# A change to a kernel

A Trainium2 kernel in raw Bass. Each change is traced through the code before it is run; then its result is given, and at the end why.

## The inputs

From the reference program:

~~~python
kernel_name = 'mk_decoder_postln_d1_seqx_r4_bc3cd4'
~~~

The reference program's inputs, by name, type and shape:

~~~text
x: float32 [4, 512, 512]
fside_BxS2xS2_0: float32 [4, 512, 512]
ctx_1024: float32 [4, 512, 256]
L0_attn_Wq: float32 [512, 512]
L0_attn_Wk: float32 [512, 512]
L0_attn_Wv: float32 [512, 512]
L0_attn_Wo: float32 [512, 512]
L0_attn_rms_w: float32 [512]
L0_ffn_gate_up_packed: int32 [2816, 64]
L0_ffn_gate_up_scales: float16 [4, 2816]
L0_ffn_down_packed: int32 [512, 176]
L0_ffn_down_scales: float16 [11, 512]
~~~

## The kernel

This version passes the check below. Parts that the changes do not touch are left out, as marked.

~~~python
from contextlib import ExitStack
import numpy as np
import concourse.bass as bass
from concourse import mybir
ALU = mybir.AluOpType
ACT = mybir.ActivationFunctionType
AX = mybir.AxisListType
F32 = mybir.dt.float32
F32R = mybir.dt.float32r
F16 = mybir.dt.float16
BF16 = mybir.dt.bfloat16
U16 = mybir.dt.uint16
P = 128
B, T, E = 4, 512, 512
NC = T // P
NK = E // P
H, D = 16, 32
HG = P // D
NG = H // HG
ROT = D // 4
RMS_EPS = 1e-5
LN_EPS = 1e-5
TABLE = {}
_at = 0
for _name, _width in (("ident", P), ("cos", NC * ROT), ("sin", NC * ROT), ("k_decay", H), ("chunk_decay", NG),
                      ("block_mask", P), ("ones", P), ("q_decay", NG * P)):
# ... lines 27 to 29 left out
def constant_tables():
    f32, f64 = np.float32, np.float64
    linspace = np.linspace(0.0, 1.0, ROT, dtype=f32)
    freq = (f64(f32(1.0 / 1024.0)) ** linspace.astype(f64)).astype(f32)
    theta = (np.arange(T, dtype=f32)[:, None] * freq[None, :]).astype(f32).astype(f64)
    start = 2.0 ** (-2.0 ** (-(np.log2(H) - 3)))
    slopes = np.array([start * start ** i for i in range(H)], dtype=f32)
# ... lines 37 to 39 left out
    def put(name, a):
        lo, hi = TABLE[name]
        table[:, lo:hi] = a.reshape(P, hi - lo)
    put("ident", np.eye(P))
    put("ones", np.ones((P, P)))
    put("cos", np.cos(theta).reshape(NC, P, ROT).transpose(1, 0, 2))
    put("sin", np.sin(theta).reshape(NC, P, ROT).transpose(1, 0, 2))
    put("k_decay", r[None, :] ** (P - 1.0 - pos[:, None]))
    head_of = np.arange(NG)[None, :] * HG + (np.arange(P) // D)[:, None]
    put("chunk_decay", r[head_of] ** P)
    put("q_decay", r[head_of][:, :, None] ** (pos[None, None, :] + 1.0))
    put("block_mask", (np.arange(P)[:, None] // D == np.arange(P)[None, :] // D).astype(f32))
    diff = pos[None, :] - pos[:, None]
    causal = np.where(diff >= 0, diff, 0.0)
    heads = np.arange(NG)[None, :] * HG + np.arange(HG)[:, None]
    masks = np.where(diff[:, None, None, :] >= 0, r[heads][None, :, :, None] ** causal[:, None, None, :], 0.0)
    return table, masks.astype(f32).reshape(P, H * P)
def token_moments(nc, dve, stats, mv, mom_done, i, var_done):
    even_mean, even_m2, odd_mean, odd_m2 = (stats[:, :, n] for n in (1, 2, 4, 5))
    nc.vector.tensor_tensor(mv[:, 2, :], even_mean, odd_mean, ALU.add).then_inc(mom_done, 1)
    nc.vector.tensor_tensor(mv[:, 3, :], even_mean, odd_mean, ALU.subtract).then_inc(mom_done, 1)
    nc.vector.tensor_tensor(mv[:, 4, :], even_m2, odd_m2, ALU.add).then_inc(mom_done, 1)
    dve.wait_ge(mom_done, i * 4 + 3)
    nc.vector.tensor_scalar(mv[:, 0, :], mv[:, 2, :], 0.5, None, ALU.mult)
    nc.vector.tensor_tensor(mv[:, 3, :], mv[:, 3, :], mv[:, 3, :], ALU.mult).then_inc(mom_done, 1)
    dve.wait_ge(mom_done, i * 4 + 4)
    nc.vector.scalar_tensor_tensor(mv[:, 1, :], mv[:, 3, :], E / 4.0, mv[:, 4, :], ALU.mult, ALU.add)\
        .then_inc(var_done, 1)
I = 1408
NI = I // P
GU_TILES = 2 * NI
WORD = 8
HALF = T // 2
KH = HALF // P
QMAX = 127.0
# ... lines 75 to 80 stand in the diff
            return ctx.enter_context(nc.sbuf_tensor(name, shape, dt))
# ... lines 82 to 290 stand in the diff
                passes = [p for lh, ll, rh, rl in terms for p in ((lh, rl), (lh, rh), (ll, rh))]
# ... lines 292 to 379 stand in the diff
    quads = [(t, min(QUAD, GU_TILES - t)) for t in range(0, GU_TILES, QUAD)]
    GW, DW = E // WORD, I // WORD
    with ExitStack() as ctx:
        def sb(name, shape, dt=F32):
            return ctx.enter_context(nc.sbuf_tensor(name, shape, dt))
        gu_words = sb("gu_words", [P, GU_TILES, 2 * GW], U16)
        dn_words = sb("dn_words", [P, NK, 2 * DW], U16)
        magnitude = sb("magnitude", [P, 2 * NK * DW], U16)
        sign = sb("sign", [P, 2 * NK * DW], U16)
        gu_vals = sb("gu_vals", [P, 2, QUAD, E], U16)
        dn_vals = sb("dn_vals", [P, NK, I], U16)
        gu_scale = sb("gu_scale", [P, NK, 2 * I], F16)
        dn_scale = sb("dn_scale", [P, NI, E], F16)
        ident32 = sb("w_ident32", [P, P])
        ident = sb("w_ident", [P, P], F16)
        w_full = sb("w_full", [P, 3, QUAD * P])
        ps = [ctx.enter_context(nc.psum_tensor(f"wps{n}", [P, 512], F32)) for n in range(8)]
        gu_in, dn_in, sc_in, id_in = sem("gu_in"), sem("dn_in"), sem("sc_in"), sem("id_in")
        id_ready, bits_done, vals_done = sem("id_ready"), sem("bits_done"), sem("vals_done")
        wT_ps, w_scaled, w_hi_done, w_lo_done = sem("wT_ps"), sem("w_scaled"), sem("w_hi_done"), sem("w_lo_done")
        DOWN = len(quads)
        pieces = []
        for q, (t0, n) in enumerate(quads):
# ... lines 403 to 410 left out
        def _(sp):
            sp.dma_start(gu_words[:, :, :], gate_up_packed.rearrange("(t p) w -> p t w", p=P).bitcast(U16)).then_inc(gu_in, 16)
            sp.dma_start(dn_words[:, :, :], down_packed.rearrange("(t p) w -> p t w", p=P).bitcast(U16)).then_inc(dn_in, 16)
        @block.scalar
        def _(act):
            act.dma_start(ident32[:, :], table[:, TABLE["ident"][0]:TABLE["ident"][1]]).then_inc(id_in, 16)
            act.dma_start(gu_scale[:, :, :], gate_up_scales.rearrange("g o -> (g o)").unsqueeze(0)
                          .broadcast_to([P, NK * 2 * I]).rearrange("p (g o) -> p g o", g=NK)).then_inc(sc_in, 16)
            act.dma_start(dn_scale[:, :, :], down_scales.rearrange("g o -> (g o)").unsqueeze(0)
                          .broadcast_to([P, NI * E]).rearrange("p (g o) -> p g o", g=NI)).then_inc(sc_in, 16)
            act.wait_ge(id_in, 16)
            nc.scalar.activation(ident[:, :], ident32[:, :], ACT.Copy).then_inc(id_ready, 1)
            for m, (_, _, n, (hi, _, _), k, col) in enumerate(pieces):
                act.wait_ge(w_scaled, m + 1)
                nc.scalar.activation(hi[:, k, col:col + n * P], w_full[:, m % 3, 0:n * P], ACT.Copy)\
                    .then_inc(w_hi_done, 1)
        @block.gpsimd
        def _(pool):
            for m, (_, _, n, (hi, lo, _), k, col) in enumerate(pieces):
                pool.wait_ge(w_hi_done, m + 1)
                nc.gpsimd.tensor_tensor(lo[:, k, col:col + n * P], w_full[:, m % 3, 0:n * P],
                                        hi[:, k, col:col + n * P].bitcast(F32), ALU.subtract).then_inc(w_lo_done, 1)
            pool.wait_ge(w_lo_done, len(pieces))
        @block.vector
        def _(dve):
# ... lines 436 to 458 left out
            def scale_piece(m):
                _, _, n, (_, _, scale), k, col = pieces[m]
# ... lines 461 to 463 left out
                nc.vector.scalar_tensor_tensor(w_full[:, m % 3, 0:n * P], as_f16(ps[m % 8][:, 0:n * P // 2]), 2.0 ** 14,
# ... lines 465 to 481 left out
        def _(pe):
            pe.wait_ge(id_ready, 1)
            for m, (q, k, n, _, _, _) in enumerate(pieces):
# ... lines 485 to 487 left out
                for t in range(n):
                    vals = dn_vals[:, t, k * P:(k + 1) * P] if q == DOWN else gu_vals[:, q % 2, t, k * P:(k + 1) * P]
                    last = nc.tensor.transpose(as_f16(ps[m % 8][:, t * P // 2:(t + 1) * P // 2]), as_f16(vals), ident[:, :])
                last.then_inc(wT_ps, 1)
# ... lines 492 to 498 left out
def expert_ffn_phase(nc, sem, x1, expert_w, expert_v, table, wgu_hi, wgu_lo, wdn_hi, wdn_lo, x2,
                     out):
    assert len(EXPERT_USES) % 2 == 0
    with ExitStack() as ctx:
        def sb(name, shape, dt=F32):
            return ctx.enter_context(nc.sbuf_tensor(name, shape, dt))
        tab = sb("e_tab", [P, 2, P])
        ident, ones = tab[:, 0, :], tab[:, 1, :]
# ... lines 507 to 519 left out
        stats = sb("e_stats", [P, NC, 6])
        mv = sb("e_mv", [P, 5, NC])
# ... lines 522 to 528 left out
        ps = [ctx.enter_context(nc.psum_tensor(f"eps{n}", [P, 512], F32)) for n in range(8)]
        tab_in, x1_in, w_in, v_in = sem("e_tab_in"), sem("x1_in"), sem("w_in"), sem("v_in")
        biases_set = sem("biases_set")
        full = [sem("bank6_full"), sem("bank7_full")]
        drained = [sem("bank6_drained"), sem("bank7_drained")]
# ... lines 534 to 543 left out
        h_hi_done, h_lo_done, down_read, y_ps = sem("h_hi_done"), sem("h_lo_done"), sem("down_read"), sem("f_y_ps")
# ... lines 545 to 551 left out
        w_v = expert_w.rearrange("b (c p) e -> b p c e", p=P)
        v_v = expert_v.rearrange("b (c p) e -> b p c e", p=P)
        def bank(use):
            return ps[6 + EXPERT_USES.index(use) % 2]
        def wait_full(eng, b, use):
            n = EXPERT_USES.index(use)
            eng.wait_ge(full[n % 2], b * USES + n // 2 + 1)
        def wait_drained(eng, b, use):
            n = EXPERT_USES.index(use)
            eng.wait_ge(drained[n % 2], b * USES + n // 2 + 1)
# ... lines 562 to 573 left out
        def drain_sem(use):
            return drained[EXPERT_USES.index(use) % 2]
        block = ctx.enter_context(nc.Block())
        @block.sync
        def _(sp):
            sp.dma_start(ident, table[:, TABLE["ident"][0]:TABLE["ident"][1]]).then_inc(tab_in, 16)
            sp.dma_start(ones, table[:, TABLE["ones"][0]:TABLE["ones"][1]]).then_inc(tab_in, 16)
            for b in range(B):
                if b > 0:
                    wait_full(sp, b - 1, f"vq{KH - 1}")
                sp.dma_start(w[:, :, :], w_v[b]).then_inc(w_in, 16)
                if b > 0:
                    sp.wait_ge(x2_done, b * NC)
                    sp.dma_start(x2_v[b - 1], xb[:, :, :]).then_inc(x2_stored, 16)
                    sp.wait_ge(x2_stored, b * 16)
                    sp.wait_ge(x2T_ps, b * NK)
                sp.dma_start(xb[:, :, :], x1_v[b]).then_inc(x1_in, 16)
                if b > 1:
                    sp.wait_ge(out_done, (b - 1) * NC)
                    sp.dma_start(out_v[b - 2], xc[:, :, :]).then_inc(out_stored, 16)
# ... lines 594 to 609 left out
        def _(act):
# ... lines 611 to 615 left out
            def to_integers(b, layer, weights):
                src = (v if layer else w) if weights else act_s
# ... lines 618 to 621 left out
                for c in range(NC):
                    nc.scalar.activation(src[:, c, 0:width], src[:, c, 0:width], ACT.Identity, bias=plus_round,
                                         scale=inv[:, c:c + 1]).then_inc(rounded, 1)
# ... lines 625 to 650 left out
            def ln_root(b):
# ... lines 652 to 677 left out
            def rms_root(b):
# ... lines 679 to 706 left out
        def _(dve):
# ... lines 708 to 743 left out
            def scale_columns(b, use, src, width):
                wait_full(dve, b, use)
                for c in range(NC):
                    step = nc.vector.tensor_tensor(act_s[:, c, 0:width] if use[0] in "xa" else src[:, c, 0:width],
# ... lines 748 to 756 left out
            def clip(b, layer, weights):
                src = (v if layer else w) if weights else act_s
# ... lines 759 to 812 left out
            def residual(b):
                wait_drained(dve, b, "v_scale")
                for c in range(NC):
# ... lines 816 to 821 left out
                    step = nc.vector.bn_stats(stats[:, c, :], xb[:, c, :])
# ... lines 823 to 839 left out
            def split_x2T(b):
                for k in range(NK):
                    dve.wait_ge(x2T_hi_done, b * NK + k + 1)
                    step = nc.vector.tensor_tensor(x2T_lo[:, k, :], ps[4 + k][:, :], x2T_hi[:, k, :].bitcast(F32),
# ... lines 844 to 888 left out
        def _(pe):
            pe.wait_ge(tab_in, 32)
            def start_use(b, use):
                n = EXPERT_USES.index(use)
                if not isinstance(b, int) or b * USES + n // 2 > 0:
                    pe.wait_ge(drained[n % 2], b * USES + n // 2)
                return full[n % 2]
            def transpose_columns(b, use, src, width):
                filled = start_use(b, use)
                for k in range(width // P):
                    last = nc.tensor.transpose(bank(use)[:, k * P:(k + 1) * P], src[:, k * P:(k + 1) * P], ident)
                last.then_inc(filled, 1)
            def rows_of(b, use, kt, count):
                filled = start_use(b, use)
                pe.wait_ge(diag_done, b * 6 + count)
                for k in range(kt):
                    last = nc.tensor.matmul(bank(use)[:, k * P:(k + 1) * P], ones, diag[:, (count + 1) % 2, k, :], start=True, stop=True)
                last.then_inc(filled, 1)
            def quantised(b, prefix, src, kt, count):
                for k in range(kt):
                    filled = start_use(b, f"{prefix}{k}")
                    for c in range(NC):
                        if k == 0:
                            pe.wait_ge(clipped, (b * 4 + count) * 2 + c // 2 + 1)
                        last = nc.tensor.transpose(bank(f"{prefix}{k}")[:, c * P:(c + 1) * P],
# ... lines 914 to 1015 left out
def build(nc, a, x1, x2, out):
    with ExitStack() as ctx:
        def sem(name):
            return ctx.enter_context(nc.semaphore(name))
# ... lines 1020 to 1035 left out
    table, masks = constant_tables()
# ... lines 1037 to 1048 left out
~~~

## The check

Each version is built for the chip and then run in the instruction-level simulator with its race detector on. The run must end, and the outputs must be finite and agree with the reference within bounds. A version can fail by a data race, a semaphore race, a deadlock, NaN or inf, wrong values, a read of memory that it has not written, or a refusal by the build. The simulator fills memory that was never written with NaN and refuses most reads of bytes that still belong to an earlier tile.

## Change 1, to the kernel above

~~~diff
--- before.py
+++ after.py
@@ -75,6 +75,17 @@
 Q_EPS = 1e-6
 FFN_EPS = 1e-6
 ROUND = 1.5 * 2.0 ** 23
+ATTENTION_USES = {
+    0: [(u, c) for c in range(NC) for u in ("q", "v")],
+    1: [("k", c) for c in range(NC)],
+    2: [(f"s{j}", c) for c in range(NC) for j in range(0, HG, 2)],
+    3: [(f"s{j}", c) for c in range(NC) for j in range(1, HG, 2)],
+    4: [("xT", c) for c in range(NC)],
+    5: [(u, c) for c in range(NC) for u in ("qT", "y")],
+    6: [(u, c) for c in range(NC) for u in ("kT", "kv", "ss") if u != "kv" or c < NC - 1],
+    7: [("attn", c) for c in range(NC)],
+}
+ATTENTION_USE = {use: (n, at) for n, uses in ATTENTION_USES.items() for at, use in enumerate(uses)}
 def attention_phase(nc, sem, x, w_q, w_k, w_v, w_o, rms_w, table, masks, x1):
     with ExitStack() as ctx:
         def sb(name, shape, dt=F32):
@@ -82,209 +93,262 @@
         tab = sb("tab", [P, TABLE_W])
         mask = sb("mask", [P, HG, NG, P])
         rms_col = sb("rms_col", [P, NK])
-        wqkv_hi = sb("wqkv_hi", [P, NK, 3 * E], F32R)
-        wqkv_lo = sb("wqkv_lo", [P, NK, 3 * E], F32R)
+        wqkv_hi = sb("wqkv_hi", [P, 3, NK, E], F32R)
+        wqkv_lo = sb("wqkv_lo", [P, 3, NK, E], F32R)
         wo_hi = sb("wo_hi", [P, NK, E], F32R)
         wo_lo = sb("wo_lo", [P, NK, E], F32R)
+        raw = sb("raw", [P, 4, NK, E])
         x_in = sb("x_in", [P, NC, E])
         z = sb("z", [P, NC, E])
-        feat_hi = sb("feat_hi", [P, NK, T], F32R)
-        feat_lo = sb("feat_lo", [P, NK, T], F32R)
-        qkv = sb("qkv", [P, NC, 3 * E])
-        kd = sb("kd", [P, NC - 1, E])
+        xT_hi = sb("xT_hi", [P, 2, NK, P], F32R)
+        xT_lo = sb("xT_lo", [P, 2, NK, P], F32R)
+        qkv = sb("qkv", [P, 2, 3 * E])
+        kd = sb("kd", [P, 2, E])
         rot = sb("rot", [P, 4, 2 * H, ROT])
-        qT = sb("qT", [P, NC, NG, P])
-        kT = sb("kT", [P, NC, NG, P])
-        qdT = sb("qdT", [P, NC, NG, P])
-        masked = sb("masked", [P, 2, HG, NG, P])
+        qT_hi, qT_lo, kT_hi, kT_lo = (sb(name, [P, NG, P], F32R) for name in ("qT_hi", "qT_lo", "kT_hi", "kT_lo"))
+        qdT = sb("qdT", [P, NG, P])
+        masked = sb("masked", [P, HG, NG, P])
         kv_new = sb("kv_new", [P, NG, P])
         kv_old = sb("kv_old", [P, NG, P])
         kv = sb("kv", [P, 2, NG, P])
-        sq = sb("sq", [P, NC, NG, P])
-        rms = sb("rms", [P, 3, NC])
+        o_hi = sb("o_hi", [P, NG, P], F32R)
+        o_lo = sb("o_lo", [P, NG, P], F32R)
+        sq = sb("sq", [P, NG, P])
+        rms = sb("rms", [P, 2, NC])
         stats = sb("stats", [P, NC, 6])
         mv = sb("mv", [P, 5, NC])
         ln = sb("ln", [P, 2, NC])
         eps = sb("eps", [P, 1])
         ps = [ctx.enter_context(nc.psum_tensor(f"ps{n}", [P, 512], F32)) for n in range(8)]
-        wqkv_raw = qkv
-        wo_raw = masked[:, 0].rearrange("p j g c -> p (j g c)").rearrange("p (k n) -> p k n", k=NK)
         def const(name):
             return tab[:, TABLE[name][0]:TABLE[name][1]]
         ident = const("ident")
-        tab_in, mask_in, wqkv_in, wo_in = sem("tab_in"), sem("mask_in"), sem("wqkv_in"), sem("wo_in")
+        tab_in, mask_in, w_in, wo_in = sem("tab_in"), sem("mask_in"), [sem(f"w{n}_in") for n in "qkv"], sem("wo_in")
         x_loaded, res_loaded, x1_stored = sem("x_loaded"), sem("res_loaded"), sem("x1_stored")
+        x_first = sem("x_first")
         eps_set, wo_scaled = sem("eps_set"), sem("wo_scaled")
         w_hi, w_ready = sem("w_hi"), sem("w_ready")
-        xT_ps, feat_hi_x, feat_lo_x = sem("xT_ps"), sem("feat_hi_x"), sem("feat_lo_x")
-        proj_ps, proj_out = sem("proj_ps"), sem("proj_out")
+        full = [sem(f"ps{n}_full") for n in range(8)]
+        drained = [sem(f"ps{n}_drained") for n in range(8)]
+        xT_hi_done, xT_lo_done = sem("xT_hi_done"), sem("xT_lo_done")
         rot_a, rot_done, kd_done = sem("rot_a"), sem("rot_done"), sem("kd_done")
-        qkT_ps, qkT_out, qd_done = sem("qkT_ps"), sem("qkT_out"), sem("qd_done")
-        score_ps, masked_done = sem("score_ps"), sem("masked_done")
-        kv_ps, kv_masked, kv_decayed, kv_done = sem("kv_ps"), sem("kv_masked"), sem("kv_decayed"), sem("kv_done")
-        attn_ps, attn_hi, attn_sq, attn_lo = sem("attn_ps"), sem("attn_hi"), sem("attn_sq"), sem("attn_lo")
-        ss_ps, rms_root, rms_inv = sem("ss_ps"), sem("rms_root"), sem("rms_inv")
-        y_ps, z_done, stat_done, var_done = sem("y_ps"), sem("z_done"), sem("stat_done"), sem("var_done")
+        qT_hi_done, kT_hi_done, qT_lo_done = sem("qT_hi_done"), sem("kT_hi_done"), sem("qT_lo_done")
+        kv_masked, kv_decayed, kv_done = sem("kv_masked"), sem("kv_decayed"), sem("kv_done")
+        attn_sq, rms_inv = sem("attn_sq"), sem("rms_inv")
+        stat_done, var_done = sem("stat_done"), sem("var_done")
         mom_done = sem("mom_done")
         ln_root, ln_inv, x1_done = sem("ln_root"), sem("ln_inv"), sem("x1_done")
         x_v = x.rearrange("b (c p) e -> b p c e", p=P)
         x1_v = x1.rearrange("b (c p) e -> b p c e", p=P)
-        proj_bank = [4, 5, 6, 7]
+        def bank(u, c):
+            return ps[ATTENTION_USE[u, c][0]]
+        def in_groups(u, c):
+            return bank(u, c)[:, :].rearrange("p (g t) -> p g t", g=NG)
+        def wait_full(eng, b, u, c):
+            n, at = ATTENTION_USE[u, c]
+            eng.wait_ge(full[n], b * len(ATTENTION_USES[n]) + at + 1)
+        def wait_drained(eng, b, u, c):
+            n, at = ATTENTION_USE[u, c]
+            eng.wait_ge(drained[n], b * len(ATTENTION_USES[n]) + at + 2)
+        def drain_sem(u, c):
+            return drained[ATTENTION_USE[u, c][0]]
+        def later(i, c, last):
+            if c < NC:
+                return [(i, c)]
+            return [] if last else [(i + 1, c - NC)]
         block = ctx.enter_context(nc.Block())
         @block.sync
         def _(sp):
+            sp.dma_start(x_in[:, 0, :], x_v[0][:, 0, :]).then_inc(x_first, 16)
             sp.dma_start(tab[:, :], table).then_inc(tab_in, 16)
-            sp.dma_start(x_in[:, :, :], x_v[0]).then_inc(x_loaded, 16)
+            sp.dma_start(raw[:, 1], w_k.rearrange("(k p) n -> p k n", p=P)).then_inc(w_in[1], 16)
+            sp.dma_start(x_in[:, 1:NC, :], x_v[0][:, 1:NC, :]).then_inc(x_loaded, 16)
+            sp.dma_start(mask[:, :, :, :], masks.rearrange("p (j g c) -> p j g c", j=HG, g=NG)).then_inc(mask_in, 16)
             for b in range(B):
                 sp.dma_start(z[:, :, :], x_v[b]).then_inc(res_loaded, 16)
                 if b + 1 < B:
-                    sp.wait_ge(xT_ps, (b + 1) * NK)
+                    wait_full(sp, b, "xT", NC - 1)
                     sp.dma_start(x_in[:, :, :], x_v[b + 1]).then_inc(x_loaded, 16)
                 sp.wait_ge(x1_done, (b + 1) * NC)
                 sp.dma_start(x1_v[b], z[:, :, :]).then_inc(x1_stored, 16)
                 sp.wait_ge(x1_stored, (b + 1) * 16)
         @block.scalar
         def _(act):
-            for n, w in enumerate((w_q, w_k, w_v)):
-                act.dma_start(wqkv_raw[:, :, n * E:(n + 1) * E], w.rearrange("(k p) n -> p k n", p=P)).then_inc(wqkv_in, 16)
-            act.dma_start(wo_raw, w_o.rearrange("(k p) n -> p k n", p=P)).then_inc(wo_in, 16)
-            act.dma_start(rms_col[:, :], rms_w.rearrange("(k p) -> p k", p=P), allow_slow_non_contiguous=True).then_inc(wo_in, 16)
-            act.dma_start(mask[:, :, :, :], masks.rearrange("p (j g c) -> p j g c", j=HG, g=NG)).then_inc(mask_in, 16)
-            act.wait_ge(wqkv_in, 48)
-            for k in range(NK):
-                nc.scalar.activation(wqkv_hi[:, k, :], wqkv_raw[:, k, :], ACT.Copy).then_inc(w_hi, 1)
-            act.wait_ge(wo_scaled, NK)
-            for k in range(NK):
-                nc.scalar.activation(wo_hi[:, k, :], wo_raw[:, k, :], ACT.Copy).then_inc(w_hi, 1)
+            act.dma_start(raw[:, 0], w_q.rearrange("(k p) n -> p k n", p=P)).then_inc(w_in[0], 16)
+            act.dma_start(raw[:, 2], w_v.rearrange("(k p) n -> p k n", p=P)).then_inc(w_in[2], 16)
+            act.dma_start(raw[:, 3], w_o.rearrange("(k p) n -> p k n", p=P)).then_inc(wo_in, 16)
+            act.dma_start(rms_col[:, :], rms_w.rearrange("(k p) -> p k", p=P), allow_slow_non_contiguous=True)\
+                .then_inc(wo_in, 16)
+            def weight_hi(n):
+                for k in range(NK):
+                    if n < 3:
+                        act.wait_ge(w_in[n], 16)
+                    else:
+                        act.wait_ge(wo_scaled, k + 1)
+                    dst = wqkv_hi[:, n, k, :] if n < 3 else wo_hi[:, k, :]
+                    nc.scalar.activation(dst, raw[:, n, k, :], ACT.Copy).then_inc(w_hi, 1)
+            def x_hi(b, c):
+                wait_full(act, b, "xT", c)
+                nc.scalar.activation(xT_hi[:, c % 2], in_groups("xT", c), ACT.Copy).then_inc(xT_hi_done, 1)
+            def projected(b, c, p):
+                u = "qkv"[p]
+                wait_full(act, b, u, c)
+                nc.scalar.activation(qkv[:, c % 2, p * E:(p + 1) * E], bank(u, c)[:, :], ACT.Copy)\
+                    .then_inc(drain_sem(u, c), 1)
+            def chunk(i, c, last):
+                ahead, ahead_2 = later(i, c + 1, last), later(i, c + 2, last)
+                for u, dst, done in (("qT", qT_hi, qT_hi_done), ("kT", kT_hi, kT_hi_done)):
+                    wait_full(act, i, u, c)
+                    nc.scalar.activation(dst[:, :, :], in_groups(u, c), ACT.Copy).then_inc(done, 1)
+                for b, n in ahead:
+                    projected(b, n, 0)
+                    projected(b, n, 1)
+                wait_full(act, i, "attn", c)
+                nc.scalar.activation(o_hi[:, :, :], in_groups("attn", c), ACT.Copy)
+                nc.scalar.activation(sq[:, :, :], in_groups("attn", c), ACT.Square).then_inc(attn_sq, 1)
+                for b, n in ahead:
+                    projected(b, n, 2)
+                for b, n in ahead_2:
+                    x_hi(b, n)
+                wait_full(act, i, "ss", c)
+                nc.scalar.activation(rms[:, 0, c:c + 1], bank("ss", c)[:, 0:1], ACT.Sqrt, bias=eps[:, 0:1],
+                                     scale=1.0 / E).then_inc(drain_sem("ss", c), 1)
+                if c == NC - 1:
+                    act.wait_ge(var_done, i + 1)
+                    nc.scalar.activation(ln[:, 0, :], mv[:, 1, :], ACT.Sqrt, bias=eps[:, 0:1],
+                                         scale=1.0 / E).then_inc(ln_root, 1)
+            x_hi(0, 0)
+            weight_hi(0)
+            weight_hi(1)
+            weight_hi(2)
+            x_hi(0, 1)
+            for p in range(3):
+                projected(0, 0, p)
+            weight_hi(3)
             act.wait_ge(eps_set, 1)
-            with act.Fori(0, B) as i:
-                for k in range(NK):
-                    act.wait_ge(xT_ps, i * NK + k + 1)
-                    nc.scalar.activation(feat_hi[:, k, :], ps[k][:, :], ACT.Copy).then_inc(feat_hi_x, 1)
-                for c in range(NC):
-                    for p in range(3):
-                        n = 3 * c + p
-                        act.wait_ge(proj_ps, i * 3 * NC + n + 1)
-                        if n == 0:
-                            act.wait_ge(w_ready, 2 * NK)
-                        nc.scalar.activation(qkv[:, c, p * E:(p + 1) * E], ps[proj_bank[n % 4]][:, :],
-                                             ACT.Copy).then_inc(proj_out, 1)
-                for c in range(NC):
-                    for p, dst in enumerate((qT, kT)):
-                        n = 2 * c + p
-                        act.wait_ge(qkT_ps, i * 2 * NC + n + 1)
-                        nc.scalar.activation(dst[:, c].rearrange("p g t -> p (g t)"), ps[proj_bank[n % 4]][:, :],
-                                             ACT.Copy).then_inc(qkT_out, 1)
-                for c in range(NC):
-                    act.wait_ge(attn_ps, i * NC + c + 1)
-                    src = ps[5 + c % 2][:, :].rearrange("p (g t) -> p g t", g=NG)
-                    nc.scalar.activation(feat_hi[:, :, c * P:(c + 1) * P], src, ACT.Copy).then_inc(attn_hi, 1)
-                    nc.scalar.activation(sq[:, c], src, ACT.Square).then_inc(attn_sq, 1)
-                act.wait_ge(ss_ps, i + 1)
-                nc.scalar.activation(rms[:, 0, :], ps[7][:, 0:NC], ACT.Sqrt, bias=eps[:, 0:1],
-                                     scale=1.0 / E).then_inc(rms_root, 1)
-                act.wait_ge(var_done, i + 1)
-                nc.scalar.activation(ln[:, 0, :], mv[:, 1, :], ACT.Sqrt, bias=eps[:, 0:1],
-                                     scale=1.0 / E).then_inc(ln_root, 1)
+            with act.Fori(0, B - 1) as i:
+                for c in range(NC):
+                    chunk(i, c, False)
+            for c in range(NC):
+                chunk(B - 1, c, True)
         @block.gpsimd
         def _(pool):
-            pool.wait_ge(tab_in, 16)
-            with pool.Fori(0, B) as i:
-                for c in range(NC):
-                    pool.wait_ge(proj_out, i * 3 * NC + 3 * c + 2)
-                    qk = qkv[:, c, 0:2 * E].rearrange("p (h d) -> p h d", d=D)
-                    x1v, x2v = qk[:, :, 0:ROT], qk[:, :, D // 2:D // 2 + ROT]
-                    cos = const("cos")[:, c * ROT:(c + 1) * ROT].unsqueeze(1).broadcast_to([P, 2 * H, ROT])
-                    sin = const("sin")[:, c * ROT:(c + 1) * ROT].unsqueeze(1).broadcast_to([P, 2 * H, ROT])
-                    for n, (v, f) in enumerate(((x1v, cos), (x2v, sin), (x2v, cos), (x1v, sin))):
-                        nc.gpsimd.tensor_tensor(rot[:, n], v, f, ALU.mult).then_inc(rot_a, 1)
-                    pool.wait_ge(rot_a, i * 4 * NC + 4 * (c + 1))
-                    nc.gpsimd.tensor_tensor(x1v, rot[:, 0], rot[:, 1], ALU.add).then_inc(rot_done, 1)
-                    nc.gpsimd.tensor_tensor(x2v, rot[:, 2], rot[:, 3], ALU.subtract).then_inc(rot_done, 1)
-                    pool.wait_ge(rot_done, i * 2 * NC + 2 * (c + 1))
-                    if c < NC - 1:
-                        decay = const("k_decay").unsqueeze(2).broadcast_to([P, H, D])
-                        nc.gpsimd.tensor_tensor(kd[:, c].rearrange("p (h d) -> p h d", d=D),
-                                                qkv[:, c, E:2 * E].rearrange("p (h d) -> p h d", d=D), decay,
-                                                ALU.mult).then_inc(kd_done, 1)
-                for c in range(1, NC - 1):
+            def rotate(b, c):
+                wait_drained(pool, b, "q", c)
+                wait_drained(pool, b, "k", c)
+                qk = qkv[:, c % 2, 0:2 * E].rearrange("p (h d) -> p h d", d=D)
+                x1v, x2v = qk[:, :, 0:ROT], qk[:, :, D // 2:D // 2 + ROT]
+                cos = const("cos")[:, c * ROT:(c + 1) * ROT].unsqueeze(1).broadcast_to([P, 2 * H, ROT])
+                sin = const("sin")[:, c * ROT:(c + 1) * ROT].unsqueeze(1).broadcast_to([P, 2 * H, ROT])
+                for n, (v, f) in enumerate(((x1v, cos), (x2v, sin), (x2v, cos), (x1v, sin))):
+                    nc.gpsimd.tensor_tensor(rot[:, n], v, f, ALU.mult).then_inc(rot_a, 1)
+                pool.wait_ge(rot_a, b * 4 * NC + 4 * (c + 1))
+                nc.gpsimd.tensor_tensor(x1v, rot[:, 0], rot[:, 1], ALU.add).then_inc(rot_done, 1)
+                nc.gpsimd.tensor_tensor(x2v, rot[:, 2], rot[:, 3], ALU.subtract).then_inc(rot_done, 1)
+                pool.wait_ge(rot_done, b * 2 * NC + 2 * (c + 1))
+                if c < NC - 1:
+                    decay = const("k_decay").unsqueeze(2).broadcast_to([P, H, D])
+                    nc.gpsimd.tensor_tensor(kd[:, c % 2].rearrange("p (h d) -> p h d", d=D),
+                                            qkv[:, c % 2, E:2 * E].rearrange("p (h d) -> p h d", d=D), decay,
+                                            ALU.mult).then_inc(kd_done, 1)
+            def chunk(i, c, last):
+                if 1 <= c < NC - 1:
                     pool.wait_ge(kv_done, i * (NC - 1) + c)
                     nc.gpsimd.tensor_tensor(kv_old[:, :, :], kv[:, (c - 1) % 2],
                                             const("chunk_decay").unsqueeze(2).broadcast_to([P, NG, P]),
                                             ALU.mult).then_inc(kv_decayed, 1)
+                for b, n in later(i, c + 1, last):
+                    rotate(b, n)
+            pool.wait_ge(tab_in, 16)
+            rotate(0, 0)
+            with pool.Fori(0, B - 1) as i:
+                for c in range(NC):
+                    chunk(i, c, False)
+            for c in range(NC):
+                chunk(B - 1, c, True)
         @block.vector
         def _(dve):
-            dve.sem_inc(z_done, 1)
+            for n in range(8):
+                dve.sem_inc(drained[n], 1)
             nc.vector.memset(eps[:, :], RMS_EPS).then_inc(eps_set, 1)
+            def weight_lo(n):
+                for k in range(NK):
+                    dve.wait_ge(w_hi, n * NK + k + 1)
+                    hi, lo = (wqkv_hi[:, n, k, :], wqkv_lo[:, n, k, :]) if n < 3 else (wo_hi[:, k, :], wo_lo[:, k, :])
+                    nc.vector.tensor_tensor(lo, raw[:, n, k, :], hi.bitcast(F32), ALU.subtract).then_inc(w_ready, 1)
+            def x_lo(b, c):
+                dve.wait_ge(xT_hi_done, b * NC + c + 1)
+                nc.vector.tensor_tensor(xT_lo[:, c % 2], in_groups("xT", c), xT_hi[:, c % 2].bitcast(F32),
+                                        ALU.subtract).then_inc(drain_sem("xT", c), 1)
+            def chunk(i, c, last):
+                dve.wait_ge(qT_hi_done, i * NC + c + 1)
+                step = nc.vector.tensor_tensor(qT_lo[:, :, :], in_groups("qT", c), qT_hi[:, :, :].bitcast(F32),
+                                               ALU.subtract)
+                if c > 0:
+                    step = nc.vector.tensor_tensor(qdT[:, :, :], in_groups("qT", c),
+                                                   const("q_decay").rearrange("p (g t) -> p g t", g=NG), ALU.mult)
+                step.then_inc(drain_sem("qT", c), 1)
+                dve.wait_ge(kT_hi_done, i * NC + c + 1)
+                nc.vector.tensor_tensor(kT_lo[:, :, :], in_groups("kT", c), kT_hi[:, :, :].bitcast(F32),
+                                        ALU.subtract).then_inc(drain_sem("kT", c), 1)
+                for j in range(HG):
+                    wait_full(dve, i, f"s{j}", c)
+                    nc.vector.tensor_tensor(masked[:, j], in_groups(f"s{j}", c), mask[:, j], ALU.mult)\
+                        .then_inc(drain_sem(f"s{j}", c), 1)
+                if c < NC - 1:
+                    wait_full(dve, i, "kv", c)
+                    dst = kv[:, 0] if c == 0 else kv_new
+                    nc.vector.tensor_tensor(dst[:, :, :], in_groups("kv", c),
+                                            const("block_mask").unsqueeze(1).broadcast_to([P, NG, P]),
+                                            ALU.mult).then_inc(drain_sem("kv", c), 1)
+                    if c == 0:
+                        dve.sem_inc(kv_done, 1)
+                    else:
+                        wait_drained(dve, i, "kv", c)
+                        dve.wait_ge(kv_decayed, i * (NC - 2) + c)
+                        nc.vector.tensor_tensor(kv[:, c % 2], kv_new[:, :, :], kv_old[:, :, :],
+                                                ALU.add).then_inc(kv_done, 1)
+                dve.wait_ge(attn_sq, i * NC + c + 1)
+                nc.vector.tensor_tensor(o_lo[:, :, :], in_groups("attn", c), o_hi[:, :, :].bitcast(F32),
+                                        ALU.subtract).then_inc(drain_sem("attn", c), 1)
+                for b, n in later(i, c + 2, last):
+                    x_lo(b, n)
+                wait_drained(dve, i, "ss", c)
+                nc.vector.reciprocal(rms[:, 1, c:c + 1], rms[:, 0, c:c + 1]).then_inc(rms_inv, 1)
+                dve.wait_ge(rms_inv, i * NC + c + 1)
+                if c == 0:
+                    dve.wait_ge(res_loaded, (i + 1) * 16)
+                wait_full(dve, i, "y", c)
+                nc.vector.scalar_tensor_tensor(z[:, c, :], bank("y", c)[:, :], rms[:, 1, c:c + 1], z[:, c, :],
+                                               ALU.mult, ALU.add).then_inc(drain_sem("y", c), 1)
+                wait_drained(dve, i, "y", c)
+                nc.vector.bn_stats(stats[:, c, :], z[:, c, :]).then_inc(stat_done, 1)
+                if c == NC - 1:
+                    dve.wait_ge(stat_done, (i + 1) * NC)
+                    token_moments(nc, dve, stats, mv, mom_done, i, var_done)
+                    dve.wait_ge(ln_root, i + 1)
+                    nc.vector.reciprocal(ln[:, 1, :], ln[:, 0, :]).then_inc(ln_inv, 1)
+                    dve.wait_ge(ln_inv, i + 1)
+                    for n in range(NC):
+                        nc.vector.tensor_scalar(z[:, n, :], z[:, n, :], mv[:, 0, n:n + 1], ln[:, 1, n:n + 1],
+                                                ALU.subtract, ALU.mult).then_inc(x1_done, 1)
+            x_lo(0, 0)
+            weight_lo(0)
+            weight_lo(1)
+            weight_lo(2)
+            x_lo(0, 1)
+            dve.wait_ge(wo_in, 32)
             for k in range(NK):
-                dve.wait_ge(wo_in, 32)
-                nc.vector.tensor_scalar(wo_raw[:, k, :], wo_raw[:, k, :], rms_col[:, k:k + 1], None,
+                nc.vector.tensor_scalar(raw[:, 3, k, :], raw[:, 3, k, :], rms_col[:, k:k + 1], None,
                                         ALU.mult).then_inc(wo_scaled, 1)
-            for k in range(NK):
-                dve.wait_ge(w_hi, k + 1)
-                nc.vector.tensor_tensor(wqkv_lo[:, k, :], wqkv_raw[:, k, :], wqkv_hi[:, k, :].bitcast(F32),
-                                        ALU.subtract).then_inc(w_ready, 1)
-            for k in range(NK):
-                dve.wait_ge(w_hi, NK + k + 1)
-                nc.vector.tensor_tensor(wo_lo[:, k, :], wo_raw[:, k, :], wo_hi[:, k, :].bitcast(F32),
-                                        ALU.subtract).then_inc(w_ready, 1)
+            weight_lo(3)
             dve.wait_ge(tab_in, 16)
             dve.wait_ge(mask_in, 16)
-            with dve.Fori(0, B) as i:
-                for k in range(NK):
-                    dve.wait_ge(feat_hi_x, i * NK + k + 1)
-                    nc.vector.tensor_tensor(feat_lo[:, k, :], ps[k][:, :], feat_hi[:, k, :].bitcast(F32),
-                                            ALU.subtract).then_inc(feat_lo_x, 1)
-                for c in range(1, NC):
-                    dve.wait_ge(qkT_out, i * 2 * NC + 2 * c + 1)
-                    nc.vector.tensor_tensor(qdT[:, c], qT[:, c],
-                                            const("q_decay").rearrange("p (g t) -> p g t", g=NG),
-                                            ALU.mult).then_inc(qd_done, 1)
-                def mask_scores(c):
-                    for j in range(HG):
-                        dve.wait_ge(score_ps, i * NC + c + 1)
-                        nc.vector.tensor_tensor(masked[:, c % 2, j], ps[j][:, :].rearrange("p (g t) -> p g t", g=NG),
-                                                mask[:, j], ALU.mult).then_inc(masked_done, 1)
-                mask_scores(0)
-                for c in range(NC):
-                    if c < NC - 1:
-                        dve.wait_ge(kv_ps, i * (NC - 1) + c + 1)
-                        dst = kv[:, 0] if c == 0 else kv_new
-                        step = nc.vector.tensor_tensor(dst[:, :, :], ps[4][:, :].rearrange("p (g t) -> p g t", g=NG),
-                                                       const("block_mask").unsqueeze(1).broadcast_to([P, NG, P]),
-                                                       ALU.mult)
-                        if c == 0:
-                            step.then_inc(kv_done, 1)
-                        else:
-                            step.then_inc(kv_masked, 1)
-                            dve.wait_ge(kv_masked, i * (NC - 2) + c)
-                            dve.wait_ge(kv_decayed, i * (NC - 2) + c)
-                            nc.vector.tensor_tensor(kv[:, c % 2], kv_new[:, :, :], kv_old[:, :, :],
-                                                    ALU.add).then_inc(kv_done, 1)
-                        mask_scores(c + 1)
-                    dve.wait_ge(attn_sq, i * NC + c + 1)
-                    nc.vector.tensor_tensor(feat_lo[:, :, c * P:(c + 1) * P],
-                                            ps[5 + c % 2][:, :].rearrange("p (g t) -> p g t", g=NG),
-                                            feat_hi[:, :, c * P:(c + 1) * P].bitcast(F32),
-                                            ALU.subtract).then_inc(attn_lo, 1)
-                dve.wait_ge(rms_root, i + 1)
-                nc.vector.reciprocal(rms[:, 1, :], rms[:, 0, :]).then_inc(rms_inv, 1)
-                dve.wait_ge(rms_inv, i + 1)
-                dve.wait_ge(res_loaded, (i + 1) * 16)
-                for c in range(NC):
-                    dve.wait_ge(y_ps, i * NC + c + 1)
-                    nc.vector.scalar_tensor_tensor(z[:, c, :], ps[c][:, :], rms[:, 1, c:c + 1], z[:, c, :],
-                                                   ALU.mult, ALU.add).then_inc(z_done, 1)
-                    dve.wait_ge(z_done, i * NC + c + 2)
-                    nc.vector.bn_stats(stats[:, c, :], z[:, c, :]).then_inc(stat_done, 1)
-                dve.wait_ge(stat_done, (i + 1) * NC)
-                token_moments(nc, dve, stats, mv, mom_done, i, var_done)
-                dve.wait_ge(ln_root, i + 1)
-                nc.vector.reciprocal(ln[:, 1, :], ln[:, 0, :]).then_inc(ln_inv, 1)
-                dve.wait_ge(ln_inv, i + 1)
-                for c in range(NC):
-                    nc.vector.tensor_scalar(z[:, c, :], z[:, c, :], mv[:, 0, c:c + 1], ln[:, 1, c:c + 1],
-                                            ALU.subtract, ALU.mult).then_inc(x1_done, 1)
+            with dve.Fori(0, B - 1) as i:
+                for c in range(NC):
+                    chunk(i, c, False)
+            for c in range(NC):
+                chunk(B - 1, c, True)
         @block.tensor
         def _(pe):
             def product(out, terms):
@@ -292,88 +356,100 @@
                 for n, (lhs, rhs) in enumerate(passes):
                     last = nc.tensor.matmul(out, lhs, rhs, start=(n == 0), stop=(n == len(passes) - 1))
                 return last
+            def start_use(b, u, c):
+                n, at = ATTENTION_USE[u, c]
+                pe.wait_ge(drained[n], b * len(ATTENTION_USES[n]) + at + 1)
+                return full[n]
+            def transpose_x(b, c):
+                filled = start_use(b, "xT", c)
+                for k in range(NK):
+                    last = nc.tensor.transpose(bank("xT", c)[:, k * P:(k + 1) * P], x_in[:, c, k * P:(k + 1) * P],
+                                               ident)
+                last.then_inc(filled, 1)
+            def project(b, c, p):
+                u = "qkv"[p]
+                filled = start_use(b, u, c)
+                wait_drained(pe, b, "xT", c)
+                product(bank(u, c)[:, :], [(xT_hi[:, c % 2, k, :], xT_lo[:, c % 2, k, :], wqkv_hi[:, p, k, :],
+                                            wqkv_lo[:, p, k, :]) for k in range(NK)]).then_inc(filled, 1)
+            def chunk(i, c, last):
+                ahead, ahead_2 = later(i, c + 1, last), later(i, c + 2, last)
+                pe.wait_ge(rot_done, i * 2 * NC + 2 * (c + 1))
+                for p, u in enumerate(("qT", "kT")):
+                    filled = start_use(i, u, c)
+                    for g in range(NG):
+                        step = nc.tensor.transpose(bank(u, c)[:, g * P:(g + 1) * P],
+                                                   qkv[:, c % 2, p * E + g * P:p * E + (g + 1) * P], ident)
+                    step.then_inc(filled, 1)
+                for b, n in ahead:
+                    project(b, n, 0)
+                wait_drained(pe, i, "qT", c)
+                wait_drained(pe, i, "kT", c)
+                for j in range(HG):
+                    filled = start_use(i, f"s{j}", c)
+                    rows = slice(j * D, (j + 1) * D)
+                    for g in range(NG):
+                        step = product(bank(f"s{j}", c)[:, g * P:(g + 1) * P],
+                                       [(kT_hi[rows, g, :], kT_lo[rows, g, :], qT_hi[rows, g, :], qT_lo[rows, g, :])])
+                    step.then_inc(filled, 1)
+                for b, n in ahead:
+                    project(b, n, 1)
+                wait_drained(pe, i, "v", c)
+                if c < NC - 1:
+                    pe.wait_ge(kd_done, i * (NC - 1) + c + 1)
+                    filled = start_use(i, "kv", c)
+                    for g in range(NG):
+                        step = nc.tensor.matmul(bank("kv", c)[:, g * P:(g + 1) * P], kd[:, c % 2, g * P:(g + 1) * P],
+                                                qkv[:, c % 2, 2 * E + g * P:2 * E + (g + 1) * P], start=True, stop=True)
+                    step.then_inc(filled, 1)
+                filled = start_use(i, "attn", c)
+                out = bank("attn", c)
+                if c > 0:
+                    pe.wait_ge(kv_done, i * (NC - 1) + c)
+                    for g in range(NG):
+                        nc.tensor.matmul(out[:, g * P:(g + 1) * P], kv[:, (c - 1) % 2, g, :], qdT[:, g, :],
+                                         start=(g == 0), stop=False, skip_group_check=True)
+                wait_drained(pe, i, f"s{HG - 2}", c)
+                wait_drained(pe, i, f"s{HG - 1}", c)
+                for g in range(NG):
+                    for j in range(HG):
+                        h = g * HG + j
+                        step = nc.tensor.matmul(out[j * D:(j + 1) * D, g * P:(g + 1) * P],
+                                                qkv[:, c % 2, 2 * E + h * D:2 * E + (h + 1) * D],
+                                                masked[:, j, g, :], start=(c == 0 and g == 0), stop=True,
+                                                skip_group_check=True)
+                step.then_inc(filled, 1)
+                for b, n in ahead:
+                    project(b, n, 2)
+                for b, n in ahead_2:
+                    if n == 0:
+                        pe.wait_ge(x_loaded, (b + 1) * 16)
+                    transpose_x(b, n)
+                pe.wait_ge(attn_sq, i * NC + c + 1)
+                filled = start_use(i, "ss", c)
+                for g in range(NG):
+                    step = nc.tensor.matmul(bank("ss", c)[:, 0:1], sq[:, g, :], const("ones")[:, 0:1],
+                                            start=(g == 0), stop=(g == NG - 1))
+                step.then_inc(filled, 1)
+                wait_drained(pe, i, "attn", c)
+                filled = start_use(i, "y", c)
+                product(bank("y", c)[:, :], [(o_hi[:, k, :], o_lo[:, k, :], wo_hi[:, k, :], wo_lo[:, k, :])
+                                             for k in range(NK)]).then_inc(filled, 1)
             pe.wait_ge(tab_in, 16)
-            with pe.Fori(0, B) as i:
-                pe.wait_ge(x_loaded, (i + 1) * 16)
-                pe.wait_ge(z_done, i * NC + 1)
-                for k in range(NK):
-                    for c in range(NC):
-                        last = nc.tensor.transpose(ps[k][:, c * P:(c + 1) * P], x_in[:, c, k * P:(k + 1) * P], ident)
-                    last.then_inc(xT_ps, 1)
-                pe.wait_ge(w_ready, 2 * NK)
-                pe.wait_ge(feat_lo_x, (i + 1) * NK)
-                for c in range(NC):
-                    for p in range(3):
-                        n = 3 * c + p
-                        if n >= 4:
-                            pe.wait_ge(proj_out, i * 3 * NC + n - 3)
-                        cols, out_cols = slice(c * P, (c + 1) * P), slice(p * E, (p + 1) * E)
-                        product(ps[proj_bank[n % 4]][:, :],
-                                [(feat_hi[:, k, cols], feat_lo[:, k, cols], wqkv_hi[:, k, out_cols],
-                                  wqkv_lo[:, k, out_cols]) for k in range(NK)]).then_inc(proj_ps, 1)
-                for c in range(NC):
-                    pe.wait_ge(rot_done, i * 2 * NC + 2 * (c + 1))
-                    for p in range(2):
-                        n = 2 * c + p
-                        if c < 2:
-                            pe.wait_ge(proj_out, (i + 1) * 3 * NC)
-                        else:
-                            pe.wait_ge(qkT_out, i * 2 * NC + n - 3)
-                        for g in range(NG):
-                            last = nc.tensor.transpose(ps[proj_bank[n % 4]][:, g * P:(g + 1) * P],
-                                                       qkv[:, c, p * E + g * P:p * E + (g + 1) * P], ident)
-                        last.then_inc(qkT_ps, 1)
-                def scores(c):
-                    if c > 0:
-                        pe.wait_ge(masked_done, (i * NC + c) * HG)
-                    for g in range(NG):
-                        for j in range(HG):
-                            rows = slice(j * D, (j + 1) * D)
-                            last = nc.tensor.matmul(ps[j][:, g * P:(g + 1) * P], kT[rows, c, g, :], qT[rows, c, g, :],
-                                                    start=True, stop=True)
-                    last.then_inc(score_ps, 1)
-                pe.wait_ge(qkT_out, (i + 1) * 2 * NC)
-                scores(0)
-                for c in range(NC):
-                    if c < NC - 1:
-                        pe.wait_ge(kd_done, i * (NC - 1) + c + 1)
-                        if c > 0:
-                            pe.wait_ge(kv_done, i * (NC - 1) + c)
-                        for g in range(NG):
-                            last = nc.tensor.matmul(ps[4][:, g * P:(g + 1) * P], kd[:, c, g * P:(g + 1) * P],
-                                                    qkv[:, c, 2 * E + g * P:2 * E + (g + 1) * P],
-                                                    start=True, stop=True)
-                        last.then_inc(kv_ps, 1)
-                        scores(c + 1)
-                    bank = ps[5 + c % 2]
-                    if c >= 2:
-                        pe.wait_ge(attn_lo, i * NC + c - 1)
-                    if c > 0:
-                        pe.wait_ge(kv_done, i * (NC - 1) + c)
-                        pe.wait_ge(qd_done, i * (NC - 1) + c)
-                        for g in range(NG):
-                            nc.tensor.matmul(bank[:, g * P:(g + 1) * P], kv[:, (c - 1) % 2, g, :], qdT[:, c, g, :],
-                                             start=(g == 0), stop=False, skip_group_check=True)
-                    pe.wait_ge(masked_done, (i * NC + c + 1) * HG)
-                    for g in range(NG):
-                        for j in range(HG):
-                            h = g * HG + j
-                            last = nc.tensor.matmul(bank[j * D:(j + 1) * D, g * P:(g + 1) * P],
-                                                    qkv[:, c, 2 * E + h * D:2 * E + (h + 1) * D],
-                                                    masked[:, c % 2, j, g, :], start=(c == 0 and g == 0), stop=True,
-                                                    skip_group_check=True)
-                    last.then_inc(attn_ps, 1)
-                pe.wait_ge(attn_sq, (i + 1) * NC)
-                for c in range(NC):
-                    for g in range(NG):
-                        last = nc.tensor.matmul(ps[7][:, c:c + 1], sq[:, c, g, :], const("ones")[:, 0:1],
-                                                start=(g == 0), stop=(g == NG - 1))
-                last.then_inc(ss_ps, 1)
-                for c in range(NC):
-                    pe.wait_ge(attn_lo, i * NC + c + 1)
-                    cols = slice(c * P, (c + 1) * P)
-                    product(ps[c][:, :], [(feat_hi[:, k, cols], feat_lo[:, k, cols], wo_hi[:, k, :], wo_lo[:, k, :])
-                                          for k in range(NK)]).then_inc(y_ps, 1)
+            pe.wait_ge(x_first, 16)
+            transpose_x(0, 0)
+            for p in range(3):
+                pe.wait_ge(w_ready, (p + 1) * NK)
+                project(0, 0, p)
+                if p == 0:
+                    pe.wait_ge(x_loaded, 16)
+                    transpose_x(0, 1)
+            pe.wait_ge(w_ready, 4 * NK)
+            with pe.Fori(0, B - 1) as i:
+                for c in range(NC):
+                    chunk(i, c, False)
+            for c in range(NC):
+                chunk(B - 1, c, True)
 def ffn_weight_phase(nc, sem, gate_up_packed, gate_up_scales, down_packed, down_scales, table, wgu_hi, wgu_lo, wdn_hi,
                      wdn_lo):
     QUAD = 4
~~~

### Trace

1. Hunks in order.
- Hunk 1 adds `ATTENTION_USES`: bank 0 q/v, 1 k, 2 s0/s2, 3 s1/s3, 4 xT, 5 qT/y, 6 kT/kv/ss, 7 attn.
- Hunk 2, buffers: new `raw`, `xT_hi/lo`, `qT/kT_hi/lo` (F32R), `o_hi/lo`; `qkv`, `kd` get two slots; `masked`, `sq`, `qdT` one.
- Hunk 2, semaphores: `full[8]`, `drained[8]`, `x_first`, `w_in[3]`, the `*_hi_done` set; ACT, Pool and DVE become per-chunk pipelines; `dve.sem_inc(kv_done, 1)` appears.
- Hunk 3: PE runs per chunk with `start_use`; scores go through `product` on F32R rows.

2. Space per partition: tab 3920, mask 8192, weights 65536, `raw` 32768, `x_in`+`z` 16384, xT 8192, `qkv` 12288, `kd`+`rot` 8192, q/kT 8192, `qdT` 2048, `masked` 8192, kv buffers 8192, `o` 4096, `sq` 2048. That is about 188,240 bytes against about 202,600 before, so the phase shrinks.

3. Bank counters. Each `drained[n]` starts at 1. `start_use` needs `b*len+at+1` (all earlier uses drained); `wait_drained` needs `+2` (this use drained). Does PE fill in table order? Bank 0: q0, v0 in the prologue, then q(c+1), v(c+1) in chunk c. Bank 5: qT(c), y(c). Bank 6: kT0, kv0, ss0, ..., kT3, ss3, length 11. For b=0: kT0 needs 1, kv0 needs 2, ss0 needs 3; batch 1's kT0 needs 12, reached after eleven drains. ACT drains ss and DVE drains kT and kv, but every drain follows its own fill, and that fill follows the previous drain, so each value has a single source.

4. Prologue. xT0 fills `full[4]`=1, `x_hi(0,0)`, then `x_lo(0,0)` gives `drained[4]`=2. `project(0,0,0)` needs `w_ready` 4 and `drained[4]` 2; `transpose_x(0,1)` needs `x_loaded` 16. v0 needs `drained[0]` 2, from `projected(0,0,0)`, which ACT reaches after `x_hi(0,1)`. `weight_hi(3)` needs `wo_scaled`, which DVE raises after `x_lo(0,1)` and `wo_in` 32, both DMAs. `w_ready` reaches 16 and no cycle forms. `raw[:, n]` is written by its own DMA before `weight_hi(n)` reads it.

5. Steady flow. In chunk c PE needs `rot_done` 2(c+1), from `rotate` in Pool's chunk c-1, which needs q(c), k(c) drained by ACT in chunk c-1. DVE's `kv_decayed` wait at c=1 (value 1) is met by Pool's first step of chunk 1, which needs `kv_done` 1 from chunk 0. At c=2, `transpose_x(i+1, 0)` needs `x_loaded` `(i+2)*16`; SP issues that load after `wait_full(sp, b, "xT", 3)`, filled in chunk 1. In the last batch `later` returns nothing for c+1=4 on all engines alike. No deadlock is found.

6. PSUM conflicts. Banks 4, 5, 6, 7 are read by ACT and then by DVE behind `xT_hi_done`, `qT_hi_done`, `kT_hi_done`, `attn_sq`. Row tiles s0 (partitions 0-31) and s2 (64-95) share bank 2; `start_use(i, "s2", c)` needs s0 drained, which separates them, and s1/s3 likewise in bank 3. In scores each g group has `start` on its first pass and ends before the next begins, so cleared bits harm nothing. In attn at c=0, `start` at g=0 runs once per quadrant j; later g overwrite cleared columns. Whether an F32R matmul on a 32-row tile is accepted, the Trainium skill does not say.

7. Slot reuse. The Trainium skill, "TensorE: Matmul & The Clock Gate", states that matmuls finish in program order, so a `full` increment covers earlier PE reads. `qkv[:, (c+1)%2]` is rewritten behind `full` of q/k/v(c+1), after chunk c-1's readers; `xT_hi[:, c%2]` behind xT(c+2); `sq`, `o_hi` behind attn(c+1); `masked` behind s_j; `kd[:, c%2]` behind q(c) drained, which follows chunk c-2's kv matmul. `kv_old` at c=2 is rewritten behind `kv_done` 2, raised by the add that read it. `qT_lo` (c>0) and `o_hi` carry no increment of their own; their readers rely on the next datapath instruction of that engine. This point is softer and stays open as a secondary risk.

8. `kv[:, 0]` at c=0. The removed code had `step.then_inc(kv_done, 1)` on the writing instruction. Now:
`nc.vector.tensor_tensor(dst[:, :, :], in_groups("kv", c), ...).then_inc(drain_sem("kv", c), 1)`
`if c == 0: dve.sem_inc(kv_done, 1)`
The write signals `drained[6]` (to 3 for i=0). No `wait_drained(dve, i, "kv", 0)` stands before `sem_inc`; that wait exists only in the `else` branch. The Trainium skill, "PSUM — Partial Sum Buffer", states that a semaphore operation done by the sequencer needs only the dispatch of earlier instructions, not their completion, and is no completion signal. So `kv_done` becomes 1 while the write of `kv[:, 0]` can still be in flight.

9. Who reads `kv[:, 0]` on that value?
- PE in chunk 1: `pe.wait_ge(kv_done, 1)`, but earlier `start_use(0, "ss", 0)` needed `drained[6]` 3, the write's own increment. Closed.
- Pool in chunk 1: `pool.wait_ge(kv_done, i * (NC - 1) + c)` = 1, then reads `kv[:, (c - 1) % 2]` = `kv[:, 0]`. Does another Pool wait cover it? Before it stand `tab_in`, `drained[0]` 4 (q1), `drained[1]` 3 (k1), `rot_a`, `rot_done`. q1 and k1 are filled by `project(b, n, 0)` and `project(b, n, 1)`, both issued on PE before the kv0 matmuls, and drained by ACT before its attn step. None of these chains passes through DVE's kv0 write. Pool arrives at this wait right after `rotate(0, 1)`, so it can be standing there when `sem_inc` fires.
DVE's write and Pool's read of `kv[:, 0]` are unordered, in batch 0 and in every later batch.

10. Is `kv_done` itself ambiguous? Values 1, 2, 3 come from `sem_inc`, the add at c=1 and the add at c=2. The next batch's `sem_inc` (4) is behind `wait_drained(dve, i, "y", 2)` and later waits, so the sources stay in order. The fault lies in the data, not the count.

11. Tail. `rms[:, 0, c]` goes from ACT to DVE behind ss drained; `rms_inv` guards the scalar operand; `z` has `res_loaded` at c=0 and y drained before `bn_stats`; SP stores after `x1_done` 4(b+1) and reloads after `x1_stored`. `eps` is read after `eps_set`. All are written before their first read.

12. Weighing. Space, counts and progress close. The missing order in steps 8 and 9 holds on every schedule and is met at the start of Pool's chunk 1 in batch 0. A refusal of the F32R row-tile matmuls would come sooner but rests on nothing printed; the uncovered `qT_lo` write is possible only. The forecast is a data race on `kv[:, 0]` between DVE's masked write and Pool's decay read.

Verdict before the run: it fails with a data race (chance of passing: 24 in 100).

### Result

The version failed with a data race.

~~~text
RaceCondition: Single-core race (core 0)
READ(kv) without proper synchronization with prior op WRITE(kv) which is DVE instruction #30, but this READ is only synchronized with DVE instructions through #27.
Prior Instruction I-573 : DVE TensorTensor wait:S[ps6_full]>=R[DVE_tmp_570] out=[dt.float32@kv_set:[[1024, 128], [1, 512]]] in=[dt.float32@ps6_set:[[512, 128], [1, 512]], dt.float32@tab_set+212:[[980, 128], [0, 4], [1, 128]]] op=AluOpType.mult  update:S[ps6_drained]++1
Current Instruction I-376 :  PL TensorTensor wait:S[kv_done]>=R[Pool_tmp_373] out=[dt.float32@kv_old_set:[[512, 128], [1, 512]]] in=[dt.float32@kv_set:[[1024, 128], [1, 512]], dt.float32@tab_set+208:[[980, 128], [1, 4], [0, 128]]] op=AluOpType.mult  update:S[kv_decayed]++1
~~~

## Trying a fix

Steps 8 and 9 found this: I-573 is DVE's masked write of `kv`, signalling only `ps6_drained`; I-376 is Pool's read behind `kv_done`. DVE #30 exceeds #27. `sem_inc(kv_done, 1)` set it off; `wait_drained(dve, i, "kv", c)` must precede both branches, keeping the bank count.

~~~diff
--- before.py
+++ after.py
@@ -302,8 +302,8 @@
                                             const("block_mask").unsqueeze(1).broadcast_to([P, NG, P]),
                                             ALU.mult).then_inc(drain_sem("kv", c), 1)
+                    wait_drained(dve, i, "kv", c)
                     if c == 0:
                         dve.sem_inc(kv_done, 1)
                     else:
-                        wait_drained(dve, i, "kv", c)
                         dve.wait_ge(kv_decayed, i * (NC - 2) + c)
                         nc.vector.tensor_tensor(kv[:, c % 2], kv_new[:, :, :], kv_old[:, :, :],
~~~

The write of `kv[:, 0]` completes before DVE passes `drained[6]` at 3, or 11 more per batch, and only then is `kv_done` raised. The wait depends on DVE's own preceding instruction, so it adds no cycle, and no count or space changes. The later `ss` drain follows PE's wait for the same value. Remaining risk is a fault that the first race hid in later chunks or in values; the reuse chains recounted from the code close. Chance of passing: 88 in 100.

The patched version passed the check.

The run confirms that order on the write of `kv[:, 0]` was what the check lacked, and that no later fault shows; the patched version was not run on a chip. It cures the fault and keeps the per-chunk pipeline. It gives up only DVE's passing on at c=0 before its own write ends. The try's "must precede both branches" is too strong: the `else` branch already had the wait, and a wait in Pool for `drained[6]` could also serve.

## Why change 1 failed

The Trainium skill, "PSUM — Partial Sum Buffer", gives the deciding rule: an increment made by the sequencer needs earlier instructions only dispatched, so it is no completion signal. The kernel before the change was protected by `step.then_inc(kv_done, 1)` on the write itself. By the same rule a chip could be harmed too: Pool could decay a stale `kv[:, 0]` into `kv_old` (not run on a chip).

The trace in hindsight. Steps 8 and 9 decided it, and they hold. Step 7's doubt on `qT_lo` and `o_hi`, which carry no increment of their own, is settled for the checker: the patched version leaves those lines alone and passed. Step 6's doubt on F32R matmuls over 32-row tiles is settled for the build, which accepted them. Neither result settles the chip. Step 2's table size of 3920 bytes follows from the printed widths, which sum to 980 elements of 4 bytes; the message's row step of 980 elements confirms it.

To carry over. When a `.then_inc` on a writing instruction is replaced by a standalone `sem_inc`, see whether the engine waits for the write's own increment before that `sem_inc`, as the patched version does. If it does not, and neither waits for the increment of a later compute instruction of its own, nor for an increment behind a chain of other engines' waits that covers the write, nor drains, the count is no proof that the write finished, and a waiter that touches the written bytes needs another wait that covers the write.
